# Gate-routing product packed into two passes with a combined high/low weight tensor, and reordered PE, ACT and DVE schedules in the steady loop

A Trainium2 kernel in raw Bass, reviewed for correctness before it was run.

## The reference

~~~python
import numpy as np
import jax
import jax.numpy as jnp
def _softmax(x, axis=-1):
    return jax.nn.softmax(x, axis=axis)
def _gelu(x):
    return jax.nn.gelu(x, approximate=True)
def _silu(x):
    return jax.nn.silu(x)
def _sigmoid(x):
    return jax.nn.sigmoid(x)
def _layernorm(x, axis=-1, eps=1e-05):
    m = jnp.mean(x, axis=axis, keepdims=True)
    v = jnp.var(x, axis=axis, keepdims=True)
    return (x - m) / jnp.sqrt(v + eps)
def _scatter_add(tgt, idx, src, axis=0):
    return tgt.at[idx].add(src)
def _segment_sum(src, seg, n):
    return jax.ops.segment_sum(src, seg, n)
kernel_name = 'mk_flamingo_gated_d1_seqx_r2_72094f'
def setup_inputs(seed: int=0):
    np.random.seed(seed)
    _w = jnp.asarray
    def _rec_inputs():
        import jax
        import jax.numpy as jnp
        _rk = jax.random.key(seed)
        x = -0.0002928 + 1 * jax.random.normal(jax.random.fold_in(_rk, 1), (8, 512, 512), jnp.float32)
        _lenS = 512 - jax.random.randint(jax.random.fold_in(_rk, 7), (8,), 0, max(1, 512 // 4) + 1, jnp.int32)
        _lenS2 = 120 - jax.random.randint(jax.random.fold_in(_rk, 8), (8,), 0, max(1, 120 // 4) + 1, jnp.int32)
        _ctx_1024P = jax.random.normal(jax.random.fold_in(_rk, 11), (8, 16, 512), jnp.float32)
        _ctx_1024c = jax.random.dirichlet(jax.random.fold_in(_rk, 511), 0.3 * jnp.ones((16,), jnp.float32), (8, 120))
        _ctx_1024t = jnp.einsum('bsk,bkd->bsd', _ctx_1024c, _ctx_1024P)
        _ctx_1024t = _ctx_1024t * jax.lax.rsqrt(jnp.mean(jnp.square(_ctx_1024t)) + 1e-12) * 0.953939
        ctx_1024 = -1.39393e-06 + 0.999914 * (_ctx_1024t + 0.3 * jax.random.normal(jax.random.fold_in(_rk, 611), (8, 120, 512), jnp.float32))
        _g = jax.random.normal(jax.random.fold_in(_rk, 9001), (2, 1), jnp.float32)
        _g = jnp.sign(_g) * jnp.maximum(jnp.abs(_g), 1.0) + (_g == 0) * 1.0
        g_xattn = _g[0]
        g_ffn = _g[1]
        return (x, ctx_1024, g_xattn, g_ffn)
    x, ctx_1024, g_xattn, g_ffn = _rec_inputs()
    def _L0_xattn_setup():
        import jax, jax.numpy as jnp
        import numpy as np
        D = 512
        H = 16
        E = 8
        DK = D // H
        B, S = (2, 1024)
        key = jax.random.key(seed)
        ks = jax.random.split(key, 16)
        sc = 1.0 / np.sqrt(D)
        inp = {'query': jax.random.normal(ks[0], (B, S, D), jnp.float32), 'key': jax.random.normal(ks[1], (B, S, D), jnp.float32), 'value': jax.random.normal(ks[2], (B, S, D), jnp.float32), 'Wq': jax.random.normal(ks[3], (D, D), jnp.float32) * sc, 'bq': jax.random.normal(ks[4], (D,), jnp.float32) * sc, 'Wk': jax.random.normal(ks[5], (D, D), jnp.float32) * sc, 'bk': jax.random.normal(ks[6], (D,), jnp.float32) * sc, 'Wv': jax.random.normal(ks[7], (D, D), jnp.float32) * sc, 'bv': jax.random.normal(ks[8], (D,), jnp.float32) * sc, 'We': jax.random.normal(ks[9], (E, D, D), jnp.float32) * sc, 'be': jax.random.normal(ks[10], (E, D), jnp.float32) * sc, 'Wo': jax.random.normal(ks[11], (D, D), jnp.float32) * sc, 'bo': jax.random.normal(ks[12], (D,), jnp.float32) * sc}
        return inp
    _L0_xattn_all = _L0_xattn_setup()
    _L0_xattn_in = {k: v for k, v in _L0_xattn_all.items() if k in ('Wq', 'bq', 'Wk', 'bk', 'Wv', 'bv', 'We', 'be', 'Wo', 'bo')}
    del _L0_xattn_all
    def _L0_ffn_setup():
        import jax, jax.numpy as jnp
        import numpy as np
        EXPERT_NUM = 8
        CAPACITY = 100
        key = jax.random.key(seed)
        k1, k2, k3 = jax.random.split(key, 3)
        B, S, H, E = (8, 1024, 512, EXPERT_NUM)
        x = jax.random.normal(k1, (B, S, H), dtype=jnp.float32)
        w_gate = jax.random.normal(k2, (H, E), dtype=jnp.float32) * 0.02
        w_expert = jax.random.normal(k3, (H, H), dtype=jnp.float32) * 0.02
        b_expert = jnp.zeros((H,), dtype=jnp.float32)
        return {'x': x, 'w_gate': w_gate, 'w_expert': w_expert, 'b_expert': b_expert}
    _L0_ffn_all = _L0_ffn_setup()
    _L0_ffn_in = {k: v for k, v in _L0_ffn_all.items() if k in ('w_gate', 'w_expert', 'b_expert')}
    del _L0_ffn_all
    return {'x': x, 'ctx_1024': ctx_1024, 'g_xattn': g_xattn, 'g_ffn': g_ffn, 'L0_xattn_Wq': _L0_xattn_in['Wq'], 'L0_xattn_bq': _L0_xattn_in['bq'], 'L0_xattn_Wk': _L0_xattn_in['Wk'], 'L0_xattn_bk': _L0_xattn_in['bk'], 'L0_xattn_Wv': _L0_xattn_in['Wv'], 'L0_xattn_bv': _L0_xattn_in['bv'], 'L0_xattn_We': _L0_xattn_in['We'], 'L0_xattn_be': _L0_xattn_in['be'], 'L0_xattn_Wo': _L0_xattn_in['Wo'], 'L0_xattn_bo': _L0_xattn_in['bo'], 'L0_ffn_w_gate': _L0_ffn_in['w_gate'], 'L0_ffn_w_expert': _L0_ffn_in['w_expert'], 'L0_ffn_b_expert': _L0_ffn_in['b_expert']}
def reference(x, ctx_1024, g_xattn, g_ffn, L0_xattn_Wq, L0_xattn_bq, L0_xattn_Wk, L0_xattn_bk, L0_xattn_Wv, L0_xattn_bv, L0_xattn_We, L0_xattn_be, L0_xattn_Wo, L0_xattn_bo, L0_ffn_w_gate, L0_ffn_w_expert, L0_ffn_b_expert):
    import jax
    import jax.numpy as jnp
    def _L0_xattn_ref(query, key, value, Wq, bq, Wk, bk, Wv, bv, We, be, Wo, bo):
        import jax, jax.numpy as jnp
        import numpy as np
        D = 512
        H = 16
        E = 8
        DK = D // H
        B, S = (2, 1024)
        b = query.shape[0]
        Q = (query @ Wq.T + bq).reshape(b, -1, H, DK).transpose(0, 2, 1, 3)
        K = (key @ Wk.T + bk).reshape(b, -1, H, DK).transpose(0, 2, 1, 3)
        V = (value @ Wv.T + bv).reshape(b, -1, H, DK).transpose(0, 2, 1, 3)
        scores = jnp.einsum('bhqd,bhkd->bhqk', Q, K) / jnp.sqrt(jnp.asarray(DK, Q.dtype))
        attn = jax.nn.softmax(scores, axis=-1)
        out = jnp.einsum('bhqk,bhkd->bhqd', attn, V)
        out = out.transpose(0, 2, 1, 3).reshape(b, -1, D)
        expert = jnp.einsum('bsd,eod->ebso', out, We) + be[:, None, None, :]
        expert = expert.mean(axis=0)
        return expert @ Wo.T + bo
    def _L0_ffn_ref(x, w_gate, w_expert, b_expert):
        import jax, jax.numpy as jnp
        import numpy as np
        EXPERT_NUM = 8
        CAPACITY = 100
        B, S, H = x.shape
        E, C = (EXPERT_NUM, CAPACITY)
        hs = x.reshape(-1, H)
        logits = hs @ w_gate
        probs = jax.nn.softmax(logits, axis=1)
        best = jnp.argmax(probs, axis=1)
        mask = jax.nn.one_hot(best, E, dtype=jnp.int32)
        gate = jnp.sum(probs * mask.astype(probs.dtype), axis=1)
        locations = jnp.cumsum(mask, axis=0) - 1
        mask = mask * (locations < C).astype(jnp.int32)
        loc_sum = jnp.sum(locations * mask, axis=1)
        new_gates = gate[:, None] * mask.astype(probs.dtype)
        loc_oh = jax.nn.one_hot(loc_sum, C, dtype=probs.dtype)
        combine = new_gates[:, :, None] * loc_oh[:, None, :]
        dispatch = (combine != 0).astype(hs.dtype)
        dispatched = jnp.einsum('tec,th->ech', dispatch, hs).reshape(E * C, H)
        expert_out = dispatched @ w_expert + b_expert
        combined = combine.reshape(-1, E * C) @ expert_out
        return combined.reshape(B, S, H)
    x = x + jnp.tanh(g_xattn[0]) * _L0_xattn_ref(_layernorm(x, axis=-1), ctx_1024, ctx_1024, L0_xattn_Wq, L0_xattn_bq, L0_xattn_Wk, L0_xattn_bk, L0_xattn_Wv, L0_xattn_bv, L0_xattn_We, L0_xattn_be, L0_xattn_Wo, L0_xattn_bo)
    x = x + jnp.tanh(g_ffn[0]) * _L0_ffn_ref(_layernorm(x, axis=-1), L0_ffn_w_gate, L0_ffn_w_expert, L0_ffn_b_expert)
    return x
_drawn_inputs = setup_inputs
def setup_inputs(seed=0):
    import zlib
    import numpy as np
    out = dict(_drawn_inputs(seed))
    spreads = {'L0_ffn_b_expert': (0.0, 0.8)}
    factors = {'L0_xattn_bq': 8.0,
     'L0_xattn_bk': 8.0,
     'L0_xattn_bv': 4.709,
     'L0_xattn_be': 4.279,
     'L0_ffn_w_gate': 3.606}
    for name, (base, spread) in spreads.items():
        noise = np.random.default_rng([zlib.crc32(name.encode()), seed]).standard_normal(out[name].shape)
        drawn = base * np.exp(spread * noise) if base else spread * noise
        out[name] = jnp.asarray(drawn.astype(out[name].dtype))
    for name, factor in factors.items():
        out[name] = (out[name] * factor).astype(out[name].dtype)
    return out
~~~

## The kernel before

This version passed the check below.

Parts that the change does not touch are left out, as marked.

~~~python
from contextlib import ExitStack
import concourse.bass as bass
from concourse import mybir
F32 = mybir.dt.float32
F32R = mybir.dt.float32r
F16 = mybir.dt.float16
BF16 = mybir.dt.bfloat16
U32 = mybir.dt.uint32
ALU = mybir.AluOpType
ACT = mybir.ActivationFunctionType
AX = mybir.AxisListType
P = 128
B, S, D = 8, 512, 512
SK = 120
H, DK = 16, 32
NE = 8
CAP = 100
NT = S // P
NK = D // P
HJ = P // DK
HALF = B // 2
QK_SCALE = 16.0
V_SCALE = 16.0
ATTN_SCALE = 4.0
RDEN_SCALE = 64.0
MIX_SCALE = 64.0
FFN_SCALE = 64.0
GATE_SCALE = 64.0
SUM_SCALE = 16.0
OUT_SCALE = 64.0
BIAS_SCALE = 16.0
SHIFT_UNIT = 1024.0
EPS = 1e-5
NX = 4
STACK = 3 * DK + 1
NW = 4
ACT_STACKS = ((2, 0), (2, 1))
STACK_DMAS = 3 * HJ - len(ACT_STACKS)
FAR = 1.0e6
def build(nc, x, ctx, g_xattn, g_ffn, Wq, bq, Wk, bk, Wv, bv, We, be, Wo, bo, w_gate, w_expert, b_expert, out):
# ... lines 41 to 45 left out
    k_scratch = nc.dram_tensor("k_scratch", (B, 3 * DK, HJ, NK * SK), F16, kind="Internal").ap()
    with ExitStack() as st:
        def sb(name, shape, dt):
            return st.enter_context(nc.sbuf_tensor(name, shape, dt))
        def sem(name):
            return st.enter_context(nc.semaphore(name))
# ... lines 52 to 56 left out
        with nc.sbuf_tensor("wkT_hi", [P, NK, D], F16) as wkT_hi, nc.sbuf_tensor("wkT_lo", [P, NK, D], F16) as wkT_lo:
# ... lines 58 to 65 left out
        head_sel = sb("head_sel", [P, NK, P], F16)
        gate_sum = sb("gate_sum", [P, 2 * NE], F32)
        low_row = sb("low_row", [P, 1], F32)
        hi_sign = sb("hi_sign", [P, 1], F32)
        wg = sb("wg", [P, NK, NE], F32)
        wgc = sb("wgc", [P, NK, 2 * NE], F32)
        wog = sb("wog", [P, NK, 2 * NE], F32)
        cb_col = sb("cb_col", [P, 1], F32)
        route_hi = sb("route_hi", [P, 2, NK, DK], F16)
        route_lo = sb("route_lo", [P, 2, NK, DK], F16)
        part_x = sb("part_x", [P, 2, S], F32)
        partT = sb("partT", [P, S], F32)
        pos_half = sb("pos_half", [P, NT], F32)
        std1 = sb("std1", [P, 3, NT], F32)
        bias_rows = sb("bias_rows", [3 * NK, P], F32)
        bias_cols = sb("bias_cols", [P, 3 * NK], F32)
        bias_unit = sb("bias_unit", [P, 3 * NK], F32)
        gates = sb("gates", [1, 2], F32)
        tanh_g = sb("tanh_g", [P, 2], F32)
# ... lines 85 to 102 left out
        with ExitStack() as pro:
            def pb(name, shape, dt):
                return pro.enter_context(nc.sbuf_tensor(name, shape, dt))
# ... lines 106 to 168 left out
        ps = st.enter_context(nc.psum_tensor("ps", [P, 8, 512], F32))
# ... lines 170 to 278 left out
        SET, SETV, N_CONST = 13, 23, 3
# ... lines 280 to 475 left out
        N_FIRST = len(units)
        FIRST_ACT = sum(u["act"] is not None for u in units)
        FIRST_DVE = sum(u["dve"] is not None for u in units)
        Q_BANK_DONE = next(u["done"] for u in reversed(units) if u["bank_no"] == 7)
# ... lines 480 to 482 left out
        N_LATE = len(units) - N_FIRST
        N_ACT = sum(u["act"] is not None for u in units)
        N_DVE = sum(u["dve"] is not None for u in units)
# ... lines 486 to 488 left out
        CTX_TURNED = 1 + max(i for i, u in enumerate(units) if u["done"] == made[("ctxT", B - 1)])
# ... lines 490 to 527 left out
        def _(e):
# ... lines 529 to 564 left out
            def turn_x(b):
                e.wait_ge(s_q, 4 * b)
                e.wait_ge(s_px, b)
                e.wait_ge(s_xhi, 4 * b)
                turn_rows(e, xnT_hi, xn_hi, s_xth)
# ... lines 570 to 575 left out
            def turn_pairs(dst, src, ready, s_):
                for pair in range(2):
                    for part in range(2):
                        e.wait_ge(ready[part][0], ready[part][1] + 2 * pair + 2)
                        e.dma_start(dst[part][:, 8 * pair:8 * (pair + 1), :],
                                    src[part].rearrange("p x c -> p (x c)")[:, 8 * P * pair:8 * P * (pair + 1)],
                                    transpose=True).then_inc(s_[pair][part], 16)
            first_units_over(e)
            for r in range(-1, B):
# ... lines 585 to 628 left out
        def _(e):
            def mm(out_, a, b, start=True, stop=True, **kw):
                return e.matmul(out_, a, b, start=start, stop=stop, **kw)
            def prepare(_, i):
                u = units[i]
                for s_, n in u["needs"] + u["free"]:
                    e.wait_ge(s_, n)
                u["pe"](e, u["bank"]).then_inc(s_pt, 1)
            for i in range(N_FIRST):
                prepare(0, i)
            e.wait_ge(s_set, SET)
            def parts3(bank, a_hi, a_lo, b_hi, b_lo, hi_wait=None, lo_wait=None, steps_of=slice(None)):
                steps = [(a_hi(k), b(k), hi_wait, k) for k in range(NK) for b in (b_hi, b_lo)]
                steps += [(a_lo(k), b_hi(k), lo_wait, k) for k in range(NK)]
                for i, (a, b, wait, k) in list(enumerate(steps))[steps_of]:
                    if wait:
                        e.wait_ge(wait[0], wait[1] + k + 1)
                    ins = mm(bank, a, b, start=(i == 0), stop=(i == len(steps) - 1))
                return ins
            def scores(b, g):
                if g == 0:
                    e.wait_ge(s_setv, SETV - 2)
                    e.wait_ge(s_set, SET + 2)
                    e.wait_ge(s_rq, 16 * STACK_DMAS * (b + 1))
# ... lines 653 to 674 left out
            def value_sums(b, g):
# ... lines 676 to 681 left out
                ins.then_inc(s_val, 1)
            def values(b, g):
                weight_sums(b, g)
                value_sums(b, g)
            def gate_mix(b, _):
                if b == 0:
                    e.wait_ge(s_pxe, 2)
                    for s_, n in made["gateT"]:
                        e.wait_ge(s_, n)
                    for k in range(NK):
                        ins = e.transpose(g0_b[:, k * NE:(k + 1) * NE], partT[0:NE, k * P:(k + 1) * P],
                                          ident[0:NE, 0:NE])
                    ins.then_inc(s_mg, 1)
            def route3(bank, part, hi, lo):
                for i, (w, a) in enumerate(((route_hi, hi), (route_lo, hi), (route_hi, lo))):
                    for k in range(NK):
                        ins = mm(bank[k * DK:(k + 1) * DK, :], w[:, part, k, :], a[:, k, :], start=(i == 0), stop=(i == 2))
                return ins
            def route_x(b, _):
                if b == 0:
                    first_units_over(e)
                e.wait_ge(s_xth, 16 * b)
                e.wait_ge(s_xtl, 16 * b)
                if ok(b - 2):
                    e.wait_ge(s_x1, 4 * (b - 1))
                if b == 0:
                    e.wait_ge(s_route, 2)
                elif b == 1:
                    e.wait_ge(s_qhi, 4)
                    e.wait_ge(s_qlo, 4)
                route3(g0_b, 0, xnT_hi, xnT_lo).then_inc(s_px, 1)
            def route_attn(b, _):
                e.wait_ge(s_ahi, 4 * b + 4)
                e.wait_ge(s_alo, 4 * b + 4)
                e.wait_ge(s_at, 4 * b + 4)
                route3(num_b, 1, attn_hi, attn_lo).then_inc(s_pat, 1)
            def logits(b, _):
                e.wait_ge(s_pte, b + 1)
                for t in range(NT):
                    ins = mm(num_b[:, t * 2 * NE:(t + 1) * 2 * NE], partT[:, t * P:(t + 1) * P], gate_sum[:, :])
                ins.then_inc(s_lg, 1)
            def q_steps(b, g, steps_of):
                col = slice(g * P, (g + 1) * P)
                return parts3(pair_b[g % 2], lambda k: wqT_hi[:, k, col], lambda k: wqT_lo[:, k, col],
                              lambda k: xnT_hi[:, k, :], lambda k: xnT_lo[:, k, :], steps_of=steps_of)
            def q_begin(b, g):
# ... lines 728 to 731 left out
                    e.wait_ge(s_xth, 16 * b)
                    e.wait_ge(s_xtl, 16 * b)
                    if ok(b - 2):
                        e.wait_ge(s_x1, 4 * (b - 1) - 1)
                    if ok(b - 3):
                        e.wait_ge(s_tab, b - 2)
                elif g == 1:
                    e.wait_ge(s_pxe, b + 1)
                    if b == 1:
                        e.wait_ge(s_mgh, 1)
                        e.wait_ge(s_mgl, 1)
                    elif ok(b - 2):
                        e.wait_ge(s_plr, b - 1)
                else:
                    e.wait_ge(s_qhi, 4 * b + g - 1)
                    e.wait_ge(s_qlo, 4 * b + g - 1)
                q_steps(b, g, slice(0, 6))
            def q_end(b, g):
                q_steps(b, g, slice(6, 3 * NK)).then_inc(s_q, 1)
            def q_tile(b, g):
                q_begin(b, g)
                q_end(b, g)
            def max_scores(b, g):
                e.wait_ge(s_qhi, 4 * b + g + 1)
                if g:
# ... lines 757 to 764 left out
            def spread_rden(b, g):
# ... lines 766 to 770 left out
                else:
                    e.wait_ge(s_at, 4 * b + g - 1)
                mm(bank, head_sel[:, g, :], rden_both[:, :]).then_inc(s_bc, 1)
            def mix_steps(b, t, steps_of):
                tok = slice(t * P, (t + 1) * P)
                return parts3(pair_b[t % 2], lambda k: attn_hi[:, k, tok], lambda k: attn_lo[:, k, tok],
                              lambda k: mixT_hi[:, k, :], lambda k: mixT_lo[:, k, :],
                              (s_ahi, 4 * b), (s_alo, 4 * b), steps_of)
            def mix_begin(b, t):
                if t < 2:
                    if ok(b + 1):
# ... lines 782 to 784 left out
                        tail_bank_free(e, "mix", t)
                else:
                    e.wait_ge(s_x1, 4 * b + t - 1)
                mix_steps(b, t, slice(0, NK))
            def mix_middle(b, t):
                mix_steps(b, t, slice(NK, 2 * NK))
            def mix_high(b, t):
                mix_begin(b, t)
                mix_middle(b, t)
            def mix_low(b, t):
                mix_steps(b, t, slice(2 * NK, 3 * NK)).then_inc(s_mix, 1)
            def max_turn(b, _):
                e.wait_ge(s_mx, 4 * b + 4)
                if ok(b - 1):
                    e.wait_ge(s_at, 4 * (b - 1) + 3)
                for t in range(NT):
                    ins = e.transpose(den_b[0:H, t * P:(t + 1) * P], neg_max[:, t, :, :], ident[:, :])
                ins.then_inc(s_mt, 1)
            def places(b, _):
                e.wait_ge(s_ch, b + 1)
                e.wait_ge(s_plr, b)
# ... lines 806 to 829 left out
            def late_unit(i):
                return prepare, 1, N_FIRST + i
            run([-1], [
                (q_tile, 1, 0), (route_x, 1, 0), (max_scores, 1, 0), (q_tile, 1, 1), (q_tile, 1, 2), (max_scores, 1, 1),
                (q_tile, 1, 3), (max_scores, 1, 2), late_unit(0), (max_scores, 1, 3), late_unit(1), (max_turn, 1, 0),
                late_unit(2), late_unit(3), (scores, 1, 0), late_unit(4), late_unit(5),
            ])
            run(range(0, B - 1), [
                (logits, -1, 0), (table_rows, -2, 0), (scores, 0, 1), (values, 0, 0), (scores, 0, 2),
                (values, 0, 1), (route_x, 1, 0), (scores, 0, 3), (gate_mix, 0, 0), (q_tile, 1, 0),
                (values, 0, 2), (places, -1, 0), (max_scores, 1, 0), (values, 0, 3),
                (q_tile, 1, 1), (q_tile, 1, 2), (max_scores, 1, 1),
                (spread_rden, 0, 0), (spread_rden, 0, 1), (q_begin, 1, 3), (spread_rden, 0, 2), (spread_rden, 0, 3),
                (q_end, 1, 3),
                (mix_high, 0, 0), (max_scores, 1, 2), (mix_low, 0, 0), (mix_high, 0, 1),
                (max_scores, 1, 3), (mix_low, 0, 1), (route_attn, 0, 0), (mix_begin, 0, 2), (max_turn, 1, 0),
                (mix_middle, 0, 2), (mix_low, 0, 2), (mix_high, 0, 3), (scores, 1, 0), (mix_low, 0, 3),
            ])
            def row_turn(_, x_):
                e.wait_ge(s_txn, x_ + 1)
                tail_bank_free(e, "row", x_)
                for k in range(NK):
                    ins = e.transpose(tail_bank("row", x_)[:, k * P:k * P + CAP], row_n[:, x_ % 4, k * P:(k + 1) * P],
                                      ident[0:CAP, 0:CAP])
                ins.then_inc(s_tt, 1)
            def expert3(bank, hi, lo):
                steps = [(hi(k), b(k)) for k in range(NK) for b in (lambda k: wqT_hi[:, k, :], lambda k: wqT_lo[:, k, :])]
                steps += [(lo(k), wqT_hi[:, k, :]) for k in range(NK)]
# ... lines 858 to 860 left out
            def row_product(_, x_):
# ... lines 862 to 870 left out
                else:
# ... lines 872 to 874 left out
                    hi, lo = ((lambda k, a=a: a[:, (x_ - 4) * NK + k, :]) for a in row_turned)
                expert3(quad[:, x_ % 4, :], hi, lo).then_inc(s_tmm, 1)
            def last_product(_, t):
                for s_ in s_x2t[t // 2]:
                    e.wait_ge(s_, 16)
                e.wait_ge(s_to, t + 5)
                hi, lo = ((lambda k, a=a: a[:, t * NK + k, :]) for a in x2_turned)
                expert3(quad[:, t, :], hi, lo).then_inc(s_lm, 1)
            run([B - 1], [
                (logits, -1, 0), (scores, 0, 1), (values, 0, 0), (table_rows, -2, 0), (scores, 0, 2), (values, 0, 1),
# ... lines 885 to 896 left out
        def _(e):
# ... lines 898 to 910 left out
            def prepare(_, i):
                u = units[i]
                if u["act"] is not None:
                    e.wait_ge(s_pt, i + 1)
                    u["act"](e, u["bank"]).then_inc(s_pa, 1)
            def x_hi(b, t):
                e.wait_ge(s_xn, 4 * b + t + 1)
                e.wait_ge(s_xth, 16 * (b - 1))
# ... lines 919 to 948 left out
            def attn_high(b, g):
                e.wait_ge(s_at, 4 * b + g + 1)
                e.wait_ge(s_mix, 4 * b)
                e.wait_ge(s_pat, b)
                act(attn_hi[:, g, :], attn[:, g, :]).then_inc(s_ahi, 1)
            def exp(b, g):
                if b == 0 and g == 0:
                    e.wait_ge(s_ws, NE - 1)
                e.wait_ge(s_sc, 4 * b + g + 1)
                e.wait_ge(s_val, max(0, 4 * b + g - 1))
                act(probs[:, g % 2, :, :], quad[0:SK, :, :], ACT.Exp,
                    scale=1.0 / (QK_SCALE * QK_SCALE * float(DK) ** 0.5)).then_inc(s_ex, 1)
            def q_high(b, g):
                e.wait_ge(s_q, 4 * b + g + 1)
                e.wait_ge(s_rq, 16 * STACK_DMAS * b)
                e.wait_ge(s_ms, 4 * b)
                act(q_hi[:, g, :], pair_b[g % 2], ACT.Identity, bias=bias_cols[:, g:g + 1]).then_inc(s_qhi, 1)
            def stack_q(b, i):
# ... lines 967 to 969 left out
                act(q_stack[part * DK:(part + 1) * DK, j, :, :],
                    q_hi[j * DK:(j + 1) * DK, :, :]).then_inc(s_rsk, 1)
            def value_out(b, g):
                e.wait_ge(s_val, 4 * b + g + 1)
                e.wait_ge(s_ahi, 4 * b)
                e.wait_ge(s_alo, 4 * b)
                act(attn[:, g, :], num_b, scale=1.0 / RDEN_SCALE).then_inc(s_num, 1)
            def route_x_out(b, _):
                e.wait_ge(s_px, b + 1)
                e.wait_ge(s_pte, max(0, b - 1))
                act(part_x[:, b % 2, :], g0_b).then_inc(s_pxe, 1)
            def gate_exp(b, _):
                e.wait_ge(s_lsub, b + 1)
                act(l_exp[:, :, :], l_sub[:, :, :], ACT.Exp).then_inc(s_lexp, 1)
            def expert_high(b, _):
                if b == B - 1:
                    e.wait_ge(s_we, 16)
                    e.wait_ge(s_q, 4 * B)
                    act(wqT_hi[:, :, :], xb[:, B % NX, :, :], scale=FFN_SCALE).then_inc(s_wehi, 1)
            def gate_mix_high(b, _):
                if b == 0:
                    e.wait_ge(s_mg, 1)
                    act(route_hi[:, 1, :, NE:2 * NE],
                        g0_b[:, 0:NK * NE].rearrange("p (k e) -> p k e", k=NK)).then_inc(s_mgh, 1)
            def row_norm(_, x_):
                e.wait_ge(s_ga[x_], 16)
                e.wait_ge(s_row, 2)
                if x_ >= 4:
                    e.wait_ge(s_tt, x_ - 3)
                act(row_n[:, x_ % 4, :], rows[:, x_, :], ACT.Identity, scale=table[:, 3, x_:x_ + 1],
                    bias=row_shift[:, x_:x_ + 1]).then_inc(s_txn, 1)
            def row_high(_, x_):
                if x_ >= 4:
# ... lines 1003 to 1007 left out
                if x_ == 0:
                    e.wait_ge(s_q, 4 * B)
                    e.wait_ge(s_px, B)
                act(xnT_hi[:, :, x_ * P:x_ * P + CAP],
                    tail_bank("row", x_).rearrange("p (k s) -> p k s", k=NK)[:, :, 0:CAP]).then_inc(s_thi, 1)
# ... lines 1013 to 1016 left out
            late_unit = lambda i: (prepare, 1, N_FIRST + i)
            run([-1], [
                (q_high, 1, 0), (route_x_out, 1, 0), (sum_high, 1, 0), (q_high, 1, 1), (q_high, 1, 2), (q_high, 1, 3),
                (stack_q, 1, 0),
                (stack_q, 1, 1), late_unit(1), (x_hi, 2, 0), (x_hi, 2, 1), (shift_row, 1, 0), late_unit(2),
                (x_hi, 2, 2), (x_hi, 2, 3), late_unit(3), (exp, 1, 0), late_unit(4), late_unit(5),
            ])
            run(range(0, B - 1), [
                (exp, 0, 1), (value_out, 0, 0), (exp, 0, 2), (x_hi, 2, 0), (value_out, 0, 1), (x_hi, 2, 1),
                (route_x_out, 1, 0), (exp, 0, 3), (gate_mix_high, 0, 0), (q_high, 1, 0), (x_hi, 2, 2), (x_hi, 2, 3),
                (value_out, 0, 2), (value_out, 0, 3), (gate_exp, -1, 0),
                (q_high, 1, 1), (rden_high, 0, 0), (q_high, 1, 2), (attn_high, 0, 0), (attn_high, 0, 1),
                (attn_high, 0, 2), (attn_high, 0, 3), (q_high, 1, 3),
                (stack_q, 1, 0), (stack_q, 1, 1), (expert_high, 1, 0), (shift_row, 1, 0), (exp, 1, 0),
            ])
            run([B - 1], [
                (exp, 0, 1), (value_out, 0, 0), (gate_exp, -1, 0), (exp, 0, 2), (value_out, 0, 1),
                (exp, 0, 3), (value_out, 0, 2), (value_out, 0, 3),
                (rden_high, 0, 0), (row_norm, 0, 0), (row_high, 0, 0), (row_norm, 0, 1), (attn_high, 0, 0),
# ... lines 1036 to 1041 left out
        def _(e):
            e.memset(wgc[:, :, :], 0.0).then_inc(s_setv, 1)
            e.memset(den_sel[:, :, :], 0.0).then_inc(s_setv, 1)
            e.wait_ge(s_setv, 2)
            for g in range(NK):
                e.memset(den_sel[:, g, g::NK], 1.0 / (ATTN_SCALE * RDEN_SCALE)).then_inc(s_setv, 1)
            e.wait_ge(s_set, 2)
            for g in range(NK):
                e.tensor_tensor(head_sel[:, g, :].rearrange("p (j d) -> p j d", d=DK),
                                ident[:, g::DK].unsqueeze(2).to_broadcast([P, HJ, DK]),
                                ident[:, NK + g::DK].unsqueeze(2).to_broadcast([P, HJ, DK]),
                                ALU.add).then_inc(s_setv, 1)
            e.tensor_reduce(low_row[:, :], ident[:, :].rearrange("p (m o g) -> p o m g", o=2, g=NK)[:, 1, :, :],
                            AX.XY, ALU.add).then_inc(s_setv, 1)
            e.wait_ge(s_setv, 11)
            e.tensor_scalar(hi_sign[:, :], low_row[:, :], 2.0, -1.0, ALU.mult, ALU.add).then_inc(s_setv, 1)
            e.tensor_reduce(gate_sum[:, :], ident[:, :].rearrange("p (k c) -> p c k", k=NK)[:, 0:2 * NE, :],
                            AX.X, ALU.add).then_inc(s_setv, 1)
            e.wait_ge(s_setv, 13)
            for half, unit_of in enumerate((1.0 / GATE_SCALE, 1.0 / (ATTN_SCALE * MIX_SCALE))):
                cols = slice(half * NE, (half + 1) * NE)
                e.tensor_scalar(gate_sum[:, cols], gate_sum[:, cols], unit_of, None, ALU.mult).then_inc(s_setv, 1)
            for part in (route_hi, route_lo):
                e.memset(part[:, :, :, :], 0.0).then_inc(s_setv, 1)
            e.memset(cb_col[:, :], 0.0).then_inc(s_setv, 1)
            e.memset(wog[:, :, :], 0.0).then_inc(s_setv, 1)
            e.memset(bias_unit[:, 0:2 * NK], QK_SCALE).then_inc(s_setv, 1)
            e.memset(bias_unit[:, 2 * NK:3 * NK], 1.0).then_inc(s_setv, 1)
            e.wait_ge(s_setv, SETV - 2)
            def stats1(b, t):
                e.wait_ge(s_x[b % NX], 16 * (b // NX + 1))
                if b:
# ... lines 1074 to 1079 left out
            def prepare(_, i):
                u = units[i]
                if u["dve"] is not None:
                    e.wait_ge(s_pt, i + 1)
                    if u["act"] is not None:
                        e.wait_ge(*u["done"][0])
                    u["dve"](e, u["bank"]).then_inc(s_pv, 1)
            def normalise1(b, t):
                e.wait_ge(s_rs1, b + 1)
# ... lines 1089 to 1091 left out
                e.tensor_scalar(xn[:, t, :], xb[:, b % NX, t, :], mv[:, b % 2, t, 0:1], rstd[:, b % 2, t:t + 1],
                                ALU.subtract, ALU.mult).then_inc(s_xn, 1)
            def x_lo(b, t):
                e.wait_ge(s_xhi, 4 * (b - 1) + t + 1)
                e.wait_ge(s_xtl, 16 * (b - 1))
                e.tensor_tensor(xn_lo[:, :, t, :], xn[:, t, :].rearrange("p (k s) -> p k s", k=NK),
                                xn_hi[:, :, t, :], ALU.subtract).then_inc(s_xlo, 1)
            for i in range(N_FIRST):
                prepare(0, i)
                if units[i]["done"] == made["wg_mean"]:
                    e.wait_ge(*made["wg_mean"][0])
                    e.tensor_scalar(route_hi[:, 0, :, 0:NE], wgc[:, :, NE:2 * NE], GATE_SCALE, None,
                                    ALU.mult).then_inc(s_route, 1)
                    e.wait_ge(s_route, 1)
                    e.scalar_tensor_tensor(out=route_lo[:, 0, :, 0:NE], in0=wgc[:, :, NE:2 * NE], scalar=GATE_SCALE,
                                           in1=route_hi[:, 0, :, 0:NE], op0=ALU.mult,
                                           op1=ALU.subtract).then_inc(s_route, 1)
                if units[i]["done"] == made[("k", 1, 1)]:
                    for t in range(NT):
                        stats1(0, t)
                    moments1(0, 0)
                if units[i]["done"] == made[("v", 5)]:
                    for t in range(NT):
                        stats1(1, t)
# ... lines 1116 to 1122 left out
            def scale_bias(_, __):
                e.wait_ge(*made["gates"][0])
                e.wait_ge(*made["mix_bias"][0])
                e.wait_ge(*made["cb"][0])
                e.tensor_scalar(mix_bias[:, :], mix_bias[:, :], tanh_g[:, 0:1], None, ALU.mult).then_inc(s_setv, 1)
                e.tensor_scalar(cb_col[0:2 * NE, :], cb_col[0:2 * NE, :], tanh_g[0:2 * NE, 0:1], ATTN_SCALE * MIX_SCALE,
                                ALU.mult, ALU.mult).then_inc(s_setv, 1)
            def reciprocal(b, _):
                e.wait_ge(s_den, b + 1)
# ... lines 1132 to 1139 left out
            def divide(b, g):
                e.wait_ge(s_bc, 4 * b + g + 1)
                e.tensor_tensor(attn[:, g, :], (den_b, num_b)[g % 2], attn[:, g, :], ALU.mult).then_inc(s_at, 1)
            def x1_tile(b, t):
                e.wait_ge(s_mix, 4 * b + t + 1)
                e.wait_ge(s_xbias, b + 1)
                row = xb[:, b % NX, t, :]
                e.scalar_tensor_tensor(out=row, in0=pair_b[t % 2], scalar=1.0 / (ATTN_SCALE * MIX_SCALE), in1=row,
                                       op0=ALU.mult, op1=ALU.add).then_inc(s_x1, 1)
            def stats2(b, t):
                e.wait_ge(s_x1, 4 * b + t + 1)
# ... lines 1151 to 1161 left out
            def normalise2(b, t):
# ... lines 1163 to 1165 left out
                e.tensor_scalar(xn[:, t, :], xb[:, b % NX, t, :], mv[:, 2 + b % 2, t, 0:1],
                                rstd[:, 2 + b % 2, t:t + 1], ALU.subtract, ALU.mult).then_inc(s_x2n, 1)
            def q_low(b, g):
                e.wait_ge(s_qhi, 4 * b + g + 1)
                e.scalar_tensor_tensor(out=q_lo[:, g, :], in0=pair_b[g % 2], scalar=bias_cols[:, g:g + 1],
                                       in1=q_hi[:, g, :], op0=ALU.add, op1=ALU.subtract).then_inc(s_qlo, 1)
            def maxima(b, g):
                e.wait_ge(s_ms, 4 * b + g + 1)
                e.wait_ge(s_mt, b)
                e.tensor_reduce(neg_max[:, :, :, g], quad[:, :, 0:NT * SK].rearrange("p j (t s) -> p t j s", t=NT),
                                AX.X, ALU.max, negate=True).then_inc(s_mx, 1)
            steps = [0]
            def link(ins):
# ... lines 1179 to 1183 left out
            def route_sum(b, _):
                e.wait_ge(s_setv, SETV)
                e.wait_ge(s_pat, b + 1)
                e.wait_ge(s_pxe, b + 1)
                e.wait_ge(s_lg, b)
                e.scalar_tensor_tensor(out=partT[:, :], in0=num_b, scalar=cb_col[:, 0:1], in1=part_x[:, b % 2, :],
                                       op0=ALU.add, op1=ALU.add).then_inc(s_pte, 1)
            def logit_sum(b, _):
                e.wait_ge(s_lg, b + 1)
                e.wait_ge(s_sd1, b + 1)
                lg = num_b[:, 0:NT * 2 * NE].rearrange("p (t h e) -> p t h e", h=2, e=NE)
                link(e.tensor_tensor(l_raw[:, :, :], lg[:, :, 0, :], wide(std1[:, b % 3, :]), ALU.mult))
                e.tensor_tensor(l_raw[:, :, :], l_raw[:, :, :], lg[:, :, 1, :], ALU.add).then_inc(s_lraw, 1)
            def logit_gap(b, _):
                e.wait_ge(s_lraw, b + 1)
                link(e.tensor_reduce(l_max[:, :], l_raw[:, :, :], AX.X, ALU.max))
                link(e.tensor_tensor(l_dif[:, :, :], l_raw[:, :, :], wide(l_max[:, :]), ALU.subtract))
                e.wait_ge(s_rs2, b + 1 if b < B - 1 else B + 1)
                e.tensor_tensor(l_sub[:, :, :], l_dif[:, :, :], wide(rstd[:, 2 + b % 2, :]), ALU.mult).then_inc(s_lsub, 1)
            def choose(b, _):
                e.wait_ge(s_lsub, b + 1)
                flat = "p t e -> p (t e)"
# ... lines 1206 to 1216 left out
                        ins.then_inc(s_ch, 1)
            def gate_value(b, _):
                e.wait_ge(s_lexp, b + 1)
                e.wait_ge(s_en, b)
                link(e.tensor_reduce(l_sum[:, :], l_exp[:, :, :], AX.X, ALU.add))
                e.reciprocal(gate[:, :], l_sum[:, :]).then_inc(s_gt, 1)
            def gate_mix_low(b, _):
                if b == 0:
                    e.wait_ge(s_mgh, 1)
                    e.tensor_tensor(route_lo[:, 1, :, NE:2 * NE],
                                    g0_b[:, 0:NK * NE].rearrange("p (k e) -> p k e", k=NK),
                                    route_hi[:, 1, :, NE:2 * NE], ALU.subtract).then_inc(s_mgl, 1)
            def expert_low(b, half):
                if b < B - 1:
                    return
                e.wait_ge(s_wehi, 1)
                k = slice(2 * half, 2 * half + 2)
                e.scalar_tensor_tensor(out=wqT_lo[:, k, :], in0=xb[:, B % NX, k, :], scalar=FFN_SCALE,
                                       in1=wqT_hi[:, k, :], op0=ALU.mult, op1=ALU.subtract).then_inc(s_welo, 1)
            def read_places(b, _):
                e.wait_ge(s_pl, b + 1)
                e.wait_ge(s_ch, b + 1)
# ... lines 1239 to 1255 left out
            def add_table(b, _):
# ... lines 1257 to 1259 left out
                tab = table[:, :, :].rearrange(flat)
                e.tensor_tensor(tab, table_bank(b)[0:CAP, 0:NW * NE], tab, ALU.add).then_inc(s_tab, 1)
            late_unit = lambda i: (prepare, 1, N_FIRST + i)
            run([-1], [
                (q_low, 1, 0), (maxima, 1, 0), (q_low, 1, 1), (q_low, 1, 2), (maxima, 1, 1), (q_low, 1, 3),
                (maxima, 1, 2), (sum_low, 1, 0), late_unit(0), (maxima, 1, 3), (sum_low, 1, 1), (sum_low, 1, 2),
                (sum_low, 1, 3), (normalise1, 2, 0), (normalise1, 2, 1), (normalise1, 2, 2), (normalise1, 2, 3),
                late_unit(1), (x_lo, 2, 0), (x_lo, 2, 1), late_unit(2), (x_lo, 2, 2), (x_lo, 2, 3), late_unit(3),
                (scale_bias, 1, 0), late_unit(4),
            ])
            run(range(0, B - 1), [
                (logit_sum, -1, 0), (stats1, 2, 0), (stats1, 2, 1), (stats1, 2, 2), (stats1, 2, 3), (moments1, 2, 0),
                (add_table, -2, 0), (stats2, -1, 2), (stats2, -1, 3), (moments2, -1, 0),
                (normalise1, 2, 0), (normalise1, 2, 1), (normalise1, 2, 2), (normalise1, 2, 3),
                (logit_gap, -1, 0), (choose, -1, 0), (x_lo, 2, 0), (x_lo, 2, 1), (gate_mix_low, 0, 0), (q_low, 1, 0),
                (x_lo, 2, 2), (x_lo, 2, 3), (read_places, -1, 0),
                (reciprocal, 0, 0), (maxima, 1, 0), (rden_low, 0, 0), (q_low, 1, 1),
                (divide, 0, 0), (divide, 0, 1), (q_low, 1, 2), (divide, 0, 2), (divide, 0, 3), (maxima, 1, 1),
                (q_low, 1, 3),
                (maxima, 1, 2), (x1_tile, 0, 0), (maxima, 1, 3), (x1_tile, 0, 1),
                (route_sum, 0, 0), (stats2, 0, 0), (stats2, 0, 1), (x1_tile, 0, 2),
                (gate_value, -1, 0), (enter_rows, -1, 0), (enter_places, -1, 0), (expert_low, 1, 0),
                (x1_tile, 0, 3),
            ])
            def row_index(_, __):
# ... lines 1285 to 1287 left out
                e.scalar_tensor_tensor(out=row_ix[:, :], in0=far[:, :], scalar=-1.0, in1=table[:, 0, :],
                                       op0=ALU.add, op1=ALU.add).then_inc(s_row, 1)
                e.scalar_tensor_tensor(out=row_shift[:, :], in0=table[:, 2, :], scalar=-1.0, in1=table[:, 3, :],
                                       op0=ALU.mult, op1=ALU.mult).then_inc(s_row, 1)
                e.tensor_scalar(coef[:, :], table[:, 1, :], tanh_g[0:CAP, 1:2], 1.0 / FFN_SCALE,
                                ALU.mult, ALU.mult).then_inc(s_row, 1)
                e.tensor_scalar(bias_coef[:, :], table[:, 1, :], tanh_g[0:CAP, 1:2], None, ALU.mult).then_inc(s_row, 1)
            def row_lo(_, x_):
                e.wait_ge(s_thi, x_ + 1)
# ... lines 1297 to 1305 left out
            def row_bias(_, x_):
# ... lines 1307 to 1309 left out
                e.scalar_tensor_tensor(out=rows[:, x_, :], in0=b_bc[0:CAP, :], scalar=bias_coef[:, x_:x_ + 1],
                                       in1=rows[:, x_, :], op0=ALU.mult, op1=ALU.add).then_inc(s_rb, 1)
            def row_out(_, x_):
                e.wait_ge(s_tmm, x_ + 1)
                e.wait_ge(s_rb, x_ + 1)
                e.scalar_tensor_tensor(out=rows[:, x_, :], in0=quad[0:CAP, x_ % 4, :], scalar=coef[:, x_:x_ + 1],
                                       in1=rows[:, x_, :], op0=ALU.mult, op1=ALU.add).then_inc(s_to, 1)
            def last_attn_low(b, g):
                e.wait_ge(s_ahi, 4 * b + g + 1)
                e.wait_ge(s_mix, 4 * b)
                e.wait_ge(s_pat, b)
                e.tensor_tensor(attn_lo[:, g, :], attn[:, g, :], attn_hi[:, g, :],
                                ALU.subtract).then_inc(s_alo, 1)
# ... lines 1323 to 1325 left out
            def last_coefs(b, _):
# ... lines 1327 to 1329 left out
                e.wait_ge(s_lc, 1)
                e.tensor_scalar(last_gate[:, :], last_coef[:, :], tanh_g[:, 1:2], None, ALU.mult).then_inc(s_lc, 1)
                e.wait_ge(s_lc, 2)
                e.tensor_scalar(last_coef[:, :], last_gate[:, :], 1.0 / FFN_SCALE, None, ALU.mult).then_inc(s_lc, 1)
            def last_bias(b, t):
                e.wait_ge(s_bex, 16)
# ... lines 1336 to 1338 left out
                e.scalar_tensor_tensor(out=row, in0=b_bc[:, :], scalar=last_gate[:, t:t + 1], in1=row,
                                       op0=ALU.mult, op1=ALU.add).then_inc(s_lb, 1)
            def last_out(b, t):
                e.wait_ge(s_lm, t + 1)
# ... lines 1343 to 1345 left out
                e.scalar_tensor_tensor(out=row, in0=quad[:, t, :], scalar=last_coef[:, t:t + 1], in1=row,
                                       op0=ALU.mult, op1=ALU.add).then_inc(s_lo, 1)
            run([B - 1], [
                (logit_sum, -1, 0), (stats2, -1, 2), (stats2, -1, 3), (moments2, -1, 0),
# ... lines 1350 to 1367 left out
        def _(e):
# ... lines 1369 to 1393 left out
            def rsqrt(done_mv, s_ve, s_rs, mean_var, tmp, dst, half_c):
                e.tensor_scalar(tmp, mean_var, EPS, None, ALU.add).then_inc(s_ve, 1)
                e.wait_ge(s_ve, done_mv)
                e.tensor_tensor(dst, tmp, half_c, ALU.pow).then_inc(s_rs, 1)
# ... lines 1398 to 1489 left out
_INS = ['x', 'ctx_1024', 'g_xattn', 'g_ffn', 'L0_xattn_Wq', 'L0_xattn_bq', 'L0_xattn_Wk', 'L0_xattn_bk',
        'L0_xattn_Wv', 'L0_xattn_bv', 'L0_xattn_We', 'L0_xattn_be', 'L0_xattn_Wo', 'L0_xattn_bo',
        'L0_ffn_w_gate', 'L0_ffn_w_expert', 'L0_ffn_b_expert']
def kernel(**inputs):
# ... lines 1494 to 1499 left out
    for name in _INS:
        a = _np.ascontiguousarray(inputs[name])
        arrays[f"in_{name}_dram"] = a
        args.append(nc.dram_tensor(f"in_{name}_dram", a.shape, _mybir.dt.from_np(a.dtype), kind="ExternalInput").ap())
    out = nc.dram_tensor("out_0_dram", (B, S, D), F32, kind="ExternalOutput").ap()
# ... lines 1505 to 1508 left out
~~~

## The change

The gate projection used three fp16 passes: high weight by high data, low weight by high data, and high weight by low data. Each head block of 32 columns uses only 8, so the low weights now sit in spare columns of `route_both`. One pass therefore yields both products with the high data, and `gate_sum` adds the extra 16 rows per block. The step lists also move `places`, `read_places`, `route_attn` and some `x_hi`, `x_lo` and `mix_low` work to fill idle time on the engines.

~~~diff
--- before.py
+++ after.py
@@ -71,9 +71,9 @@
         wgc = sb("wgc", [P, NK, 2 * NE], F32)
         wog = sb("wog", [P, NK, 2 * NE], F32)
         cb_col = sb("cb_col", [P, 1], F32)
         route_hi = sb("route_hi", [P, 2, NK, DK], F16)
-        route_lo = sb("route_lo", [P, 2, NK, DK], F16)
+        route_both = sb("route_both", [P, 2, NK, DK], F16)
         part_x = sb("part_x", [P, 2, S], F32)
         partT = sb("partT", [P, S], F32)
         pos_half = sb("pos_half", [P, NT], F32)
         std1 = sb("std1", [P, 3, NT], F32)
@@ -691,12 +691,12 @@
                     for k in range(NK):
                         ins = e.transpose(g0_b[:, k * NE:(k + 1) * NE], partT[0:NE, k * P:(k + 1) * P],
                                           ident[0:NE, 0:NE])
                     ins.then_inc(s_mg, 1)
-            def route3(bank, part, hi, lo):
-                for i, (w, a) in enumerate(((route_hi, hi), (route_lo, hi), (route_hi, lo))):
+            def route2(bank, part, hi, lo):
+                for i, (w, a) in enumerate(((route_both, hi), (route_hi, lo))):
                     for k in range(NK):
-                        ins = mm(bank[k * DK:(k + 1) * DK, :], w[:, part, k, :], a[:, k, :], start=(i == 0), stop=(i == 2))
+                        ins = mm(bank[k * DK:(k + 1) * DK, :], w[:, part, k, :], a[:, k, :], start=(i == 0), stop=(i == 1))
                 return ins
             def route_x(b, _):
                 if b == 0:
                     first_units_over(e)
@@ -704,18 +704,18 @@
                 e.wait_ge(s_xtl, 16 * b)
                 if ok(b - 2):
                     e.wait_ge(s_x1, 4 * (b - 1))
                 if b == 0:
-                    e.wait_ge(s_route, 2)
+                    e.wait_ge(s_route, 3)
                 elif b == 1:
                     e.wait_ge(s_qhi, 4)
                     e.wait_ge(s_qlo, 4)
-                route3(g0_b, 0, xnT_hi, xnT_lo).then_inc(s_px, 1)
+                route2(g0_b, 0, xnT_hi, xnT_lo).then_inc(s_px, 1)
             def route_attn(b, _):
                 e.wait_ge(s_ahi, 4 * b + 4)
                 e.wait_ge(s_alo, 4 * b + 4)
                 e.wait_ge(s_at, 4 * b + 4)
-                route3(num_b, 1, attn_hi, attn_lo).then_inc(s_pat, 1)
+                route2(num_b, 1, attn_hi, attn_lo).then_inc(s_pat, 1)
             def logits(b, _):
                 e.wait_ge(s_pte, b + 1)
                 for t in range(NT):
                     ins = mm(num_b[:, t * 2 * NE:(t + 1) * 2 * NE], partT[:, t * P:(t + 1) * P], gate_sum[:, :])
@@ -737,9 +737,9 @@
                         e.wait_ge(s_tab, b - 2)
                 elif g == 1:
                     e.wait_ge(s_pxe, b + 1)
                     if b == 1:
-                        e.wait_ge(s_mgh, 1)
+                        e.wait_ge(s_mgh, 2)
                         e.wait_ge(s_mgl, 1)
                     elif ok(b - 2):
                         e.wait_ge(s_plr, b - 1)
                 else:
@@ -790,10 +790,15 @@
                 mix_steps(b, t, slice(NK, 2 * NK))
             def mix_high(b, t):
                 mix_begin(b, t)
                 mix_middle(b, t)
+            def mix_low_begin(b, t):
+                mix_steps(b, t, slice(2 * NK, 3 * NK - 1))
+            def mix_low_end(b, t):
+                mix_steps(b, t, slice(3 * NK - 1, 3 * NK)).then_inc(s_mix, 1)
             def mix_low(b, t):
-                mix_steps(b, t, slice(2 * NK, 3 * NK)).then_inc(s_mix, 1)
+                mix_low_begin(b, t)
+                mix_low_end(b, t)
             def max_turn(b, _):
                 e.wait_ge(s_mx, 4 * b + 4)
                 if ok(b - 1):
                     e.wait_ge(s_at, 4 * (b - 1) + 3)
@@ -835,15 +840,15 @@
                 late_unit(2), late_unit(3), (scores, 1, 0), late_unit(4), late_unit(5),
             ])
             run(range(0, B - 1), [
                 (logits, -1, 0), (table_rows, -2, 0), (scores, 0, 1), (values, 0, 0), (scores, 0, 2),
-                (values, 0, 1), (route_x, 1, 0), (scores, 0, 3), (gate_mix, 0, 0), (q_tile, 1, 0),
-                (values, 0, 2), (places, -1, 0), (max_scores, 1, 0), (values, 0, 3),
+                (values, 0, 1), (route_x, 1, 0), (scores, 0, 3), (gate_mix, 0, 0), (q_begin, 1, 0),
+                (places, -1, 0), (q_end, 1, 0), (values, 0, 2), (max_scores, 1, 0), (values, 0, 3),
                 (q_tile, 1, 1), (q_tile, 1, 2), (max_scores, 1, 1),
                 (spread_rden, 0, 0), (spread_rden, 0, 1), (q_begin, 1, 3), (spread_rden, 0, 2), (spread_rden, 0, 3),
                 (q_end, 1, 3),
-                (mix_high, 0, 0), (max_scores, 1, 2), (mix_low, 0, 0), (mix_high, 0, 1),
-                (max_scores, 1, 3), (mix_low, 0, 1), (route_attn, 0, 0), (mix_begin, 0, 2), (max_turn, 1, 0),
+                (mix_high, 0, 0), (mix_low_begin, 0, 0), (max_scores, 1, 2), (mix_low_end, 0, 0), (mix_high, 0, 1),
+                (max_scores, 1, 3), (route_attn, 0, 0), (mix_low, 0, 1), (mix_begin, 0, 2), (max_turn, 1, 0),
                 (mix_middle, 0, 2), (mix_low, 0, 2), (mix_high, 0, 3), (scores, 1, 0), (mix_low, 0, 3),
             ])
             def row_turn(_, x_):
                 e.wait_ge(s_txn, x_ + 1)
@@ -988,10 +993,11 @@
                     act(wqT_hi[:, :, :], xb[:, B % NX, :, :], scale=FFN_SCALE).then_inc(s_wehi, 1)
             def gate_mix_high(b, _):
                 if b == 0:
                     e.wait_ge(s_mg, 1)
-                    act(route_hi[:, 1, :, NE:2 * NE],
-                        g0_b[:, 0:NK * NE].rearrange("p (k e) -> p k e", k=NK)).then_inc(s_mgh, 1)
+                    for part in (route_hi, route_both):
+                        act(part[:, 1, :, NE:2 * NE],
+                            g0_b[:, 0:NK * NE].rearrange("p (k e) -> p k e", k=NK)).then_inc(s_mgh, 1)
             def row_norm(_, x_):
                 e.wait_ge(s_ga[x_], 16)
                 e.wait_ge(s_row, 2)
                 if x_ >= 4:
@@ -1022,9 +1028,9 @@
                 (x_hi, 2, 2), (x_hi, 2, 3), late_unit(3), (exp, 1, 0), late_unit(4), late_unit(5),
             ])
             run(range(0, B - 1), [
                 (exp, 0, 1), (value_out, 0, 0), (exp, 0, 2), (x_hi, 2, 0), (value_out, 0, 1), (x_hi, 2, 1),
-                (route_x_out, 1, 0), (exp, 0, 3), (gate_mix_high, 0, 0), (q_high, 1, 0), (x_hi, 2, 2), (x_hi, 2, 3),
+                (route_x_out, 1, 0), (x_hi, 2, 2), (exp, 0, 3), (gate_mix_high, 0, 0), (q_high, 1, 0), (x_hi, 2, 3),
                 (value_out, 0, 2), (value_out, 0, 3), (gate_exp, -1, 0),
                 (q_high, 1, 1), (rden_high, 0, 0), (q_high, 1, 2), (attn_high, 0, 0), (attn_high, 0, 1),
                 (attn_high, 0, 2), (attn_high, 0, 3), (q_high, 1, 3),
                 (stack_q, 1, 0), (stack_q, 1, 1), (expert_high, 1, 0), (shift_row, 1, 0), (exp, 1, 0),
@@ -1054,15 +1060,15 @@
             e.tensor_reduce(low_row[:, :], ident[:, :].rearrange("p (m o g) -> p o m g", o=2, g=NK)[:, 1, :, :],
                             AX.XY, ALU.add).then_inc(s_setv, 1)
             e.wait_ge(s_setv, 11)
             e.tensor_scalar(hi_sign[:, :], low_row[:, :], 2.0, -1.0, ALU.mult, ALU.add).then_inc(s_setv, 1)
-            e.tensor_reduce(gate_sum[:, :], ident[:, :].rearrange("p (k c) -> p c k", k=NK)[:, 0:2 * NE, :],
-                            AX.X, ALU.add).then_inc(s_setv, 1)
+            e.tensor_reduce(gate_sum[:, :], ident[:, :].rearrange("p (k h c) -> p c k h", k=NK, h=2),
+                            AX.XY, ALU.add).then_inc(s_setv, 1)
             e.wait_ge(s_setv, 13)
             for half, unit_of in enumerate((1.0 / GATE_SCALE, 1.0 / (ATTN_SCALE * MIX_SCALE))):
                 cols = slice(half * NE, (half + 1) * NE)
                 e.tensor_scalar(gate_sum[:, cols], gate_sum[:, cols], unit_of, None, ALU.mult).then_inc(s_setv, 1)
-            for part in (route_hi, route_lo):
+            for part in (route_hi, route_both):
                 e.memset(part[:, :, :, :], 0.0).then_inc(s_setv, 1)
             e.memset(cb_col[:, :], 0.0).then_inc(s_setv, 1)
             e.memset(wog[:, :, :], 0.0).then_inc(s_setv, 1)
             e.memset(bias_unit[:, 0:2 * NK], QK_SCALE).then_inc(s_setv, 1)
@@ -1099,12 +1105,13 @@
             for i in range(N_FIRST):
                 prepare(0, i)
                 if units[i]["done"] == made["wg_mean"]:
                     e.wait_ge(*made["wg_mean"][0])
-                    e.tensor_scalar(route_hi[:, 0, :, 0:NE], wgc[:, :, NE:2 * NE], GATE_SCALE, None,
-                                    ALU.mult).then_inc(s_route, 1)
-                    e.wait_ge(s_route, 1)
-                    e.scalar_tensor_tensor(out=route_lo[:, 0, :, 0:NE], in0=wgc[:, :, NE:2 * NE], scalar=GATE_SCALE,
+                    for part in (route_hi, route_both):
+                        e.tensor_scalar(part[:, 0, :, 0:NE], wgc[:, :, NE:2 * NE], GATE_SCALE, None,
+                                        ALU.mult).then_inc(s_route, 1)
+                    e.wait_ge(s_route, 2)
+                    e.scalar_tensor_tensor(out=route_both[:, 0, :, 2 * NE:3 * NE], in0=wgc[:, :, NE:2 * NE], scalar=GATE_SCALE,
                                            in1=route_hi[:, 0, :, 0:NE], op0=ALU.mult,
                                            op1=ALU.subtract).then_inc(s_route, 1)
                 if units[i]["done"] == made[("k", 1, 1)]:
                     for t in range(NT):
@@ -1222,9 +1229,9 @@
                 e.reciprocal(gate[:, :], l_sum[:, :]).then_inc(s_gt, 1)
             def gate_mix_low(b, _):
                 if b == 0:
                     e.wait_ge(s_mgh, 1)
-                    e.tensor_tensor(route_lo[:, 1, :, NE:2 * NE],
+                    e.tensor_tensor(route_both[:, 1, :, 3 * NE:4 * NE],
                                     g0_b[:, 0:NK * NE].rearrange("p (k e) -> p k e", k=NK),
                                     route_hi[:, 1, :, NE:2 * NE], ALU.subtract).then_inc(s_mgl, 1)
             def expert_low(b, half):
                 if b < B - 1:
@@ -1270,10 +1277,10 @@
             run(range(0, B - 1), [
                 (logit_sum, -1, 0), (stats1, 2, 0), (stats1, 2, 1), (stats1, 2, 2), (stats1, 2, 3), (moments1, 2, 0),
                 (add_table, -2, 0), (stats2, -1, 2), (stats2, -1, 3), (moments2, -1, 0),
                 (normalise1, 2, 0), (normalise1, 2, 1), (normalise1, 2, 2), (normalise1, 2, 3),
-                (logit_gap, -1, 0), (choose, -1, 0), (x_lo, 2, 0), (x_lo, 2, 1), (gate_mix_low, 0, 0), (q_low, 1, 0),
-                (x_lo, 2, 2), (x_lo, 2, 3), (read_places, -1, 0),
+                (logit_gap, -1, 0), (choose, -1, 0), (x_lo, 2, 0), (x_lo, 2, 1), (gate_mix_low, 0, 0), (read_places, -1, 0),
+                (x_lo, 2, 2), (q_low, 1, 0), (x_lo, 2, 3),
                 (reciprocal, 0, 0), (maxima, 1, 0), (rden_low, 0, 0), (q_low, 1, 1),
                 (divide, 0, 0), (divide, 0, 1), (q_low, 1, 2), (divide, 0, 2), (divide, 0, 3), (maxima, 1, 1),
                 (q_low, 1, 3),
                 (maxima, 1, 2), (x1_tile, 0, 0), (maxima, 1, 3), (x1_tile, 0, 1),
~~~

## The check

The check is the build for the chip, then a run in the instruction-level simulator with its race detector on. The run must end, and the outputs must be finite and agree with the reference within bounds. The ways it can end:

A. it passes
B. a data race: two accesses to the same memory (SBUF, PSUM or DRAM) that nothing orders, a PSUM bank conflict among them
C. a semaphore race: a wait that different increments can meet, or an increment or clear that is not ordered with a wait and can change what the wait sees
D. deadlock or hang: instructions wait on each other for ever, whether the build finds the cycle, the simulator stops, or the run times out
E. NaN or inf turns up in an output or on the way
F. wrong values: finite, but they differ from the reference by more than the check allows
G. a read of memory that was never written or still holds another tile's data, or an access out of bounds
H. the build refuses the kernel: no space, an operand or instruction that the hardware rules do not allow, or a check of the builder such as low-precision accumulation
I. the chip stops the program with an error

## The review, before the run

**Gate-mix bank, batch 0 (least trusted).** `gate_mix` transposes into `g0_b[:, 0:32]` and increments `s_mg`. `gate_mix_high` used to issue one ACT read of that bank. It now loops over `(route_hi, route_both)`, so ACT reads `g0_b` twice and takes `s_mgh` to 2.

The PE wait was raised to match (`e.wait_ge(s_mgh, 2)` in `q_begin`). The DVE wait in `gate_mix_low` is still `e.wait_ge(s_mgh, 1)`. That covers the data, because `route_hi` is written first and DVE reads only `route_hi` and `g0_b`. It no longer covers the bank: DVE reads `g0_b` while nothing orders it against ACT's second read of the same columns on all 128 partitions.

The overlap is real, not only formal. In trip 0, DVE has finished `x_lo(2,1)`, which needs from ACT only `x_hi(2,1)`. ACT still has `route_x_out`, `x_hi(2,2)` and `exp(0,3)` ahead of `gate_mix_high`. DVE is therefore likely already parked on the wait when the count reaches 1, just as ACT starts its second copy.

The Trainium skill's PSUM page says two engines in the same bank and quadrant collide, ACT read against DVE read included. Every other visible ACT/DVE pair on one bank is serialised: `q_low` waits for its `s_qhi`, and DVE's `prepare` waits for ACT's `done`. If the detector counts only pairs containing a write, this goes unseen.

**`route_both` written by two engines.** ACT writes columns 8:16 of part 1 and DVE writes 24:32, unordered. The bytes are disjoint. The earlier kernel already let `x_hi(2,1)` write `xn_hi[:, :, 1, :]` beside `x_lo(2,0)` reading `xn_hi[:, :, 0, :]`, so interleaved strides were accepted. PE first reads part 1 in `route_attn(0)`, after waiting for `s_mgh` 2 and `s_mgl` 1. Safe.

**`s_route`.** Two `tensor_scalar` copies give 2, DVE waits for 2, and the low part makes 3. PE waits for 3. Safe.

**`s_setv`.** There are still two routing memsets, so 21 increments precede `SETV - 2`. The barriers at 11 and 13 are unchanged. Safe.

**Layout and numerics.** Per block, rows 0:8 hold x high-weight sums and 16:24 x low-weight sums. Rows 8:16 and 24:32 hold the attention ones. `"p (k h c) -> p c k h"` gives c=16, k=4, h=2, so `gate_sum[p, c]` is 1 where p mod 16 equals c. All four products are summed once at the right scale.

`cb_col` is nonzero only in rows 0:16. Every PSUM row is written, since the unused weight columns are memset. Flags are right: start at i=0 and stop at i=1, each k in its own quadrant. Only fp32 summation order changes.

**`places` inside the open `q` group.** `q_begin(1,0)` accumulates in `pair_b[0]`. The waits in `q_begin(…,1)` on `s_pxe` and `s_plr` indicate that `places` and `g0_b` share `pair_b[1]`, so the open group is untouched. Neither removed predecessor ordered `places` after `route_x_out`: `values(0,2)` appears to need only `exp(0,2)` and `value_out(0,1)`, both earlier on ACT. That wait must be in the omitted body.

**Deadlock.** `places(-1)` needs `choose(-1)`, which precedes everything on DVE that needs `q_end(1,0)`. `read_places` then needs only `places`. `x_hi(2,2)` before `exp(0,3)` needs `normalise1(2,2)`, early on DVE. `mix_low_begin` needs three `attn_lo` pieces, which follow from `divide` and `attn_high`, not from `max_scores(1,2)`. `route_attn` uses `num_b`, apart from the open mix group in `pair_b[1]`. No cycle found.

**Split mix.** The slices 8:11 and 11:12 keep their original indices, so stop and `s_mix` fire once per tile. Safe.

Chances: A 33%, B 57%, C 2%, D 3%, E 0.5%, F 2%, G 0.5%, H 1.5%, I 0.5%.
Forecast: B.

## The result

The version failed with a data race.

~~~text
PsumBankConflict: PSUM bank conflict (core 0): DVE READ(ps) and the earlier Activation READ(ps) both use PSUM bank 6, partitions 0-31, and nothing orders them: the earlier instruction is Activation instruction #102 and engine DVE is only synchronized with Activation instructions through #101. Two engines may not access one 2048-byte PSUM bank within the same 32-partition quadrant at the same time, reads included and whether or not their bytes overlap (here partitions 0-127 on Activation and 0-127 on DVE): the bank is one single-ported RAM per partition and the hardware does not arbitrate. On trn2 the NEFF runs to completion and NRT reports TRAINIUM_NC_ERROR_TYPE_PSUM_COLLISION (NRT_EXEC_COMPLETED_WITH_ERR, code 1004), a colliding read can return corrupted data and a colliding Activation or DVE write is mostly dropped; measured for every pairing of a PE write, an Activation read or write and a DVE read or write in one block, clean across quadrants and across banks. Order the two with a semaphore wait, or put them on different banks. (neuron-cc's scheduler fences such pairs, in a pass concourse does not run; Tile serializes the accesses to each PSUM bank.)
Prior Instruction I-4507 : ACT Activation out=[dt.float16@route_both_set+136:[[256, 128], [32, 4], [1, 8]]] in=[dt.float32@ps_set+3072:[[4096, 128], [1, 32]], 0, 1, 0] func=ActivationFunctionType.Copy  update:S[s_mgh]++1
Current Instruction I-5525 : DVE TensorTensor wait:S[s_mgh]>=1 out=[dt.float16@route_both_set+152:[[256, 128], [32, 4], [1, 8]]] in=[dt.float32@ps_set+3072:[[4096, 128], [1, 32]], dt.float16@route_hi_set+136:[[256, 128], [32, 4], [1, 8]]] op=AluOpType.subtract  update:S[s_mgl]++1
~~~

## The repair

A later version passed the same check. Against the failing version:

~~~diff
--- before.py
+++ after.py
@@ -1223,19 +1223,19 @@
                     else:
                         ins.then_inc(s_ch, 1)
             def gate_value(b, _):
                 e.wait_ge(s_lexp, b + 1)
                 e.wait_ge(s_en, b)
                 link(e.tensor_reduce(l_sum[:, :], l_exp[:, :, :], AX.X, ALU.add))
                 e.reciprocal(gate[:, :], l_sum[:, :]).then_inc(s_gt, 1)
             def gate_mix_low(b, _):
                 if b == 0:
-                    e.wait_ge(s_mgh, 1)
+                    e.wait_ge(s_mgh, 2)
                     e.tensor_tensor(route_both[:, 1, :, 3 * NE:4 * NE],
                                     g0_b[:, 0:NK * NE].rearrange("p (k e) -> p k e", k=NK),
                                     route_hi[:, 1, :, NE:2 * NE], ALU.subtract).then_inc(s_mgl, 1)
             def expert_low(b, half):
                 if b < B - 1:
                     return
                 e.wait_ge(s_wehi, 1)
                 k = slice(2 * half, 2 * half + 2)
                 e.scalar_tensor_tensor(out=wqT_lo[:, k, :], in0=xb[:, B % NX, k, :], scalar=FFN_SCALE,
~~~

## Why

The fault is a threshold that stayed at 1 while its producer's count went to 2.

In the version before, `gate_mix_high` issued a single `act(...)` that read `g0_b[:, 0:NK * NE]` and incremented `s_mgh`. A wait for 1 in `gate_mix_low` therefore covered both the value in `route_hi` and the end of that ACT read of the bank.

The change turned that call into a loop, `for part in (route_hi, route_both):`. Both passes read the same `g0_b` columns, and each increments `s_mgh`. Everything runs only under `if b == 0:`, so the final count is 2.

The PE wait in `q_begin` was raised to `e.wait_ge(s_mgh, 2)`. The DVE wait in `gate_mix_low` still read `e.wait_ge(s_mgh, 1)`.

The order of events is as follows. ACT's first copy fills `route_hi[:, 1, :, NE:2 * NE]` and brings `s_mgh` to 1. From then on DVE may start its subtraction, which reads `g0_b`, while ACT runs its second copy from the same columns into `route_both`. Nothing orders these two reads.

The printed instructions fit this by arithmetic.

- Both inputs are at `ps_set+3072`. `ps` holds 8 × 512 = 4096 elements per partition, and 3072 / 512 = 6, so this is bank 6. The count of 32 is `NK * NE`.
- ACT's output is at `route_both_set+136`. One part is 4 × 32 = 128 elements, and 128 + 8 is part 1, column `NE`. This is the second pass of the loop.
- DVE's output is at +152 = 128 + 24, which is column `3 * NE`, so this is `gate_mix_low`. It carries `wait:S[s_mgh]>=1`.

The message says DVE is synchronised with Activation only through #101, and the conflicting read is #102. The first copy, whose increment DVE waits for, fits #101, though that instruction is not printed.

The repair is one line: `gate_mix_low` now has `e.wait_ge(s_mgh, 2)`. Only those two ACT copies increment `s_mgh` in the printed code, so a count of 2 means both reads of bank 6 are complete.

This is a cure, not a silencing. The unordered access is gone, and DVE still reads the same data. Neither ACT copy waits for anything from `gate_mix_low`, and the repaired version passed, so the stronger wait closes no cycle. Its price is at most one extra ACT copy of delay for DVE, once in the kernel.

The repair also orders DVE's write of `route_both` after ACT's write. Those bytes were already disjoint, and the message does not complain of them.

The rest of the change needed no repair. The `route_both` packing, the wider `gate_sum` reduction, the `s_route` count of 3, the split `mix_low` and the reordered step lists all stand unchanged in the version that passed.

The evidence does not settle whether the two reads overlapped in time in the simulated run; the message reports missing order. Nor does it say whether the check would also have flagged the two engines' interleaved writes to `route_both`.

## On a chip

Yes, if the two reads overlap: the Trainium skill's PSUM page measures a ScalarE read with a VectorE read on one bank and quadrant as a `PSUM_COLLISION`, where the run ends with status 1004 and colliding reads mostly return wrong data, in a smaller share of the elements when the footprint is less than a whole bank. By the code, damaged weights in part 1 of `route_both` are written once and would feed every `route_attn`. Whether the two reads would overlap on a chip was not run.

## The review in hindsight

The review named the right pair of instructions, the right wait and the right letter. The deciding step was to separate what the wait covers: "That covers the data", but "It no longer covers the bank". It got there by counting the new loop's increments against each waiter, and found the PE wait raised and the DVE wait left behind.

It left 33% on a pass because it doubted whether the detector counts a pair of reads. The page it cited includes reads against reads, and the check lists a PSUM bank conflict among the data races, so less doubt was justified. The order in `q_low` is no evidence either way, because `q_low` needs the data in `q_hi` in any case.

The claim that DVE is "likely already parked" is a timing guess. It was not needed: the tool reports that nothing orders the two reads, not that they met in time.

## What to carry to other kernels

When one producer instruction becomes several that increment the same semaphore, list every waiter on it and raise each threshold, or show why the lower one is still enough. A PSUM consumer needs an order with every access that another engine makes to that bank and quadrant, not only with the one that produces the value needed. Two reads of one bank and quadrant by ACT and DVE need an order just as a write and a read do.
